# A change to a kernel

A Trainium2 kernel in raw Bass. Each change is traced through the code before it is run; then its result is given, and at the end why.

## The inputs

From the reference program:

~~~python
kernel_name = 'mk_conv_seq_d1_conv_nhwc192_r4_ff4c45'
~~~

The reference program's inputs, by name, type and shape:

~~~text
x: float32 [16, 56, 56, 48]
L0_conv_norm1_g: float32 [48]
L0_conv_norm1_b: float32 [48]
L0_conv_qkv_w: float32 [48, 144]
L0_conv_qkv_b: float32 [144]
L0_conv_rpb_table: float32 [169, 6]
L0_conv_proj_w: float32 [48, 48]
L0_conv_proj_b: float32 [48]
L0_conv_norm2_g: float32 [48]
L0_conv_norm2_b: float32 [48]
L0_conv_fc1_w: float32 [48, 192]
L0_conv_fc1_b: float32 [192]
L0_conv_fc2_w: float32 [192, 48]
L0_conv_fc2_b: float32 [48]
~~~

## The kernel

This version passes the check below. Parts that the changes do not touch are left out, as marked.

~~~python
import numpy as np
import concourse.bass as bass
from concourse import mybir
from contextlib import ExitStack
B, H, W, C = 16, 56, 56, 48
WS, SS, NH = 7, 3, 6
N = WS * WS
HD = C // NH
HID = 4 * C
NWX = W // WS
EPS = 1e-5
UW = 16
UNITS = B * (H // WS) * NWX // UW
EDGE = UNITS - UNITS // (H // WS)
TOK = UW * N
CH = 7
PT = TOK // CH
HALF = TOK // 2
PAIRS = UW // 2
G, HP = 2, 3
GP = 64
AP_ = GP + N
FULL = 128
# ... lines 24 to 29 stand in the diff
SX, SWT = 4096.0, 64.0
SQ = 16.0
SB = SQ * SQ
SM = 4096.0
SV = 64.0
SO = 256.0
LOGP = 8 * float(np.log(2.0))
WQ = 0
WK = FULL
WV = 2 * FULL
WF1 = WV + C
WF1B = WF1 + FULL
WP = WF1B + 2 * FULL
WCOLS = WP + C
HTOK = 4 * PT
GW = HTOK + FULL - PT
TLAG = 3
PLAG = 5
def exists(u):
    return not isinstance(u, int) or 0 <= u < UNITS
def done(u):
    return min(max(u + 1, 0), UNITS) if isinstance(u, int) else u + 1
def wait(engine, semaphore, value):
    if not (isinstance(value, int) and value <= 0):
        engine.wait_ge(semaphore, value)
def t_pair(t, slot):
# ... lines 56 to 61 stand in the diff
    return (4 * done(t) + (min(k, 4) if exists(t + 1) else 0) + done(t - 4) + (1 if k > 4 and exists(t - 3) else 0)
            + done(t - 1) + (1 if k > 5 and exists(t) else 0))
def swin_block_kernel(nc, x, weights, gains, shifts, w2, b2, rpb, headrow_d, grow_d, maskt, ident, onescol, out):
    f32, f16 = mybir.dt.float32, mybir.dt.float16
    ALU, ACT, AX = mybir.AluOpType, mybir.ActivationFunctionType, mybir.AxisListType
    ctx = ExitStack()
    with ctx:
        def sb(name, shape, dt, within=ctx):
            return within.enter_context(nc.sbuf_tensor(name, shape, dt))
        def sem(name):
            return ctx.enter_context(nc.semaphore(name))
        xres = sb("xres", [PT, UNITS, CH * C], f32)
        nmean = sb("nmean", [PT, CH], f32)
        xc = [sb(f"xc{i}", [PT, CH, C], f32) for i in range(2)]
        sq = sb("sq", [PT, CH, C], f32)
        ssum = sb("ssum", [PT, CH], f32)
        sqsum = sb("sqsum", [PT, CH], f32)
        var = sb("var", [PT, CH], f32)
        rstd = sb("rstd", [PT, CH], f32)
        mhalf = sb("mhalf", [PT, CH], f32)
        xn = sb("xn", [PT, CH, C], f32)
        xtok = sb("xtok", [PT, CH, FULL], f16)
        wh = sb("wh", [HL, WCOLS], f16)
        wl = sb("wl", [HL, WCOLS], f16)
        w2h = sb("w2h", [128, 3, C], f16)
        w2l = sb("w2l", [128, 3, C], f16)
        b2t = sb("b2t", [PT, C], f32)
        idt = sb("idt", [FULL, FULL], f16)
        banks = [ctx.enter_context(nc.psum_tensor(f"bank{i}", [128, 512], f32)) for i in range(7)]
        psT = ctx.enter_context(nc.psum_tensor("psT", [128, 1024], f16))
        lin, sc, st, po = banks[0], banks[1:3], banks[3:5], banks[5:7]
        s_x = [sem(f"x_loaded{i}") for i in range(2)]
        s_const = sem("constants_loaded")
        s_prep = sem("weights_prepared")
        s_prep_p = sem("shift_products")
        s_link = sem("preparation_chain")
# ... lines 98 to 103 left out
        s_pow = sem("rstd_ready")
        s_xn = sem("normalized")
        s_xhi = sem("x_high_ready")
        s_xlo = sem("x_low_ready")
        s_xtp = sem("x_transposed")
        s_xT = sem("xT_ready")
        s_lin = sem("lin_full")
        s_linfree = sem("lin_free")
# ... lines 112 to 119 stand in the diff
        s_mtp = sem("m_transposed")
        s_mT = sem("mT_ready")
        s_mrow = sem("m_rows_written")
        s_st = sem("tscores_full")
        s_exp = sem("probs_ready")
        s_pl = sem("probs_low_ready")
        s_pv = sem("pv_done")
        s_rsum = sem("rsum_ready")
# ... lines 128 to 130 left out
        s_otp = sem("o_transposed")
        s_OT = sem("OT_ready")
        s_pads = sem("mlp_pads_ready")
        s_h = sem("hidden_full")
        s_g = sem("gelu_ready")
        s_gl = sem("gelu_low_ready")
        s_x1b = sem("x1_with_bias")
# ... lines 138 to 144 stand in the diff
            nc.vector.tensor_reduce(ssum[:, :], x_of(u), AX.X, ALU.add).then_inc(s_sum, 1)
        def ln_mean(dve, n):
            dve.wait_ge(s_sum, n)
            nc.vector.tensor_scalar(nmean[:, :], ssum[:, :], -1.0 / C, None, ALU.mult).then_inc(s_mean, 1)
        def ln_centre(pool, u, par, n):
            wait(pool, s_xn, n - 2)
            pool.wait_ge(s_mean, n)
            nc.gpsimd.tensor_tensor(xc[par][:, :, :], x_of(u), nmean[:, :].unsqueeze(2).to_broadcast([PT, CH, C]),
                                    ALU.add).then_inc(s_xc, 1)
        def ln_square(act, par, n):
            wait(act, s_sqsum, n - 1)
            act.wait_ge(s_xc, n)
            nc.scalar.activation(sq[:, :, :], xc[par][:, :, :], ACT.Square).then_inc(s_sq, 1)
        def ln_sum_squares(dve, n):
            dve.wait_ge(s_sq, n)
            wait(dve, s_var, n - 1)
            nc.vector.tensor_reduce(sqsum[:, :], sq[:, :, :], AX.X, ALU.add).then_inc(s_sqsum, 1)
        def ln_variance(dve, n):
            dve.wait_ge(s_sqsum, n)
            nc.vector.tensor_scalar(var[:, :], sqsum[:, :], 1.0 / C, EPS, ALU.mult, ALU.add).then_inc(s_var, 1)
        def ln_rsqrt(pool, n):
            wait(pool, s_xn, n - 1)
            pool.wait_ge(s_var, n)
            nc.gpsimd.tensor_tensor(rstd[:, :], var[:, :], mhalf[:, :], ALU.pow).then_inc(s_pow, 1)
        def ln_scale(pool, par, n):
            wait(pool, s_xlo, n - 1)
            pool.wait_ge(s_pow, n + 1)
            nc.gpsimd.tensor_tensor(xn[:, :, :], xc[par][:, :, :], rstd[:, :].unsqueeze(2).to_broadcast([PT, CH, C]),
                                    ALU.mult).then_inc(s_xn, 1)
        def ln_high(act, n):
            act.wait_ge(s_xn, n)
            wait(act, s_xtp, n - 1)
            nc.scalar.activation(xtok[:, :, 0:C], xn[:, :, :], ACT.Copy, scale=SX).then_inc(s_xhi, 1)
        def ln_low(dve, n):
            dve.wait_ge(s_xhi, n)
            nc.vector.scalar_tensor_tensor(xtok[:, :, C:2 * C], xn[:, :, :], SX, xtok[:, :, 0:C],
                                           ALU.mult, ALU.subtract).then_inc(s_xlo, 1)
        def x_transposes(pe, n):
            pe.wait_ge(s_xlo, n)
            for c in range(CH):
                i = nc.tensor.transpose(psT[:, c * PT:(c + 1) * PT], xtok[:, c, :], idt[0:PT, 0:PT])
            i.then_inc(s_xtp, 1)
        actx = ExitStack()
        ctx.enter_context(actx)
# ... lines 189 to 194 stand in the diff
        rpb32 = sba("rpb32", [AP_, 2, COLS], f32)
        mask32 = sba("mask32", [AP_, 4, COLS], f32)
# ... lines 197 to 213 stand in the diff
        m16 = sba("m16", [AP_, FULL], f16)
        mT = sba("mT", [HP * UW, AP_], f16)
        p32 = [sba(f"p32_{i}", [AP_, 2, HP, N], f32) for i in range(4)]
        ph = [sba(f"ph{i}", [AP_, HP, 2, GP], f16) for i in range(4)]
        pl = [sba(f"pl{i}", [AP_, HP, 2, GP], f16) for i in range(4)]
        rsum = sba("rsum", [AP_, 2, 4 * HP * 2 * G], f32)
        on = sba("on", [AP_, PAIRS, C], f32)
        otok = sba("otok", [AP_, PAIRS, FULL], f16)
        OT = sba("OT", [HL, TOK + FULL - PT], f16)
        def v_src(w, g):
            return lin[w * GP:w * GP + N, 0:PAIRS * C].rearrange("p (a g d) -> p a g d", g=G, d=HD)[:, :, g, :]
        def v_dst(V, par, w, g):
            return V[par][g * GP:g * GP + N, w, :, :, g * CP:g * CP + HD].rearrange("p a h d -> p (a h) d")
# ... lines 227 to 242 left out
        def wrapped(u, late):
            return u >= EDGE if isinstance(u, int) else late
        block = actx.enter_context(nc.Block())
        @block.sync
        def _(sp):
            def load(u, par):
                wait(sp, s_x[par], 8 * (u - par))
# ... lines 250 to 271 stand in the diff
            nc.gpsimd.memset(mhalf[:, :], -0.5).then_inc(s_pow, 1)
            pool.wait_ge(s_pow, 1)
            def step(t, par, late):
                def low(u, p):
                    pool.wait_ge(s_exp, PAIRS * u + p + 1)
                    nc.gpsimd.tensor_tensor(pl[p % 4][:, :, :, 0:N].rearrange("p a w n -> p w a n"), p32[p % 4][:, :, :, :],
                                            ph[p % 4][:, :, :, 0:N].rearrange("p a w n -> p w a n"),
                                            ALU.subtract).then_inc(s_pl, 1)
                for s in range(PAIRS):
                    u, p = t_pair(t, s)
                    if exists(u):
                        low(u, p)
                    if exists(t + 2):
                        if s == 1:
                            ln_centre(pool, t + 2, par, t + 3)
                        if s == 3:
# ... lines 288 to 307 stand in the diff
        @block.scalar
# ... lines 309 to 319 stand in the diff
                    for w in range(2):
                        for g in range(G):
                            i = nc.scalar.activation(v_dst(Vh, par, w, g), v_src(w, g), ACT.Copy, scale=SV / (SX * SWT))
                    i.then_inc(s_vhigh, 1)
                def exp(u, p):
                    act.wait_ge(s_st, PAIRS * u + p + 1)
                    wait(act, s_pv, PAIRS * u + p - 3)
                    src = st[p % 2][0:AP_, 0:2 * COLS].rearrange("p (w a n) -> p w a n", w=2, n=N)
                    nc.scalar.activation(ph[p % 4][:, :, :, 0:N].rearrange("p a w n -> p w a n"), src, ACT.Exp,
                                         scale=1.0 / SB)
                    nc.scalar.activation(p32[p % 4][:, :, :, :], src, ACT.Exp, scale=1.0 / SB).then_inc(s_exp, 1)
                for s in range(PAIRS):
# ... lines 332 to 337 left out
                    u, p = t_pair(t, s)
                    if exists(u):
                        exp(u, p)
                    if exists(t - 3) and s == 1:
                        act.wait_ge(s_otp, done(t - 3))
                        nc.scalar.activation(OT[:, 0:TOK].rearrange("p (w n) -> p w n", n=N),
                                             psT[0:HL, :].rearrange("p (w n) -> p w n", n=GP)[:, :, 0:N],
# ... lines 345 to 355 stand in the diff
                    if exists(t + 2) and s == 7:
                        act.wait_ge(s_xtp, done(t + 2))
                        nc.scalar.activation(xT[par][:, :, 0:N], psT[0:HL, 0:TOK].rearrange("p (w n) -> p w n", n=N),
                                             ACT.Copy).then_inc(s_xT, 1)
            def prepare():
                act.wait_ge(s_prep, 1)
            attention_phase(act, step, prepare)
        @block.tensor
        def _(pe):
            pe.wait_ge(s_const, NCONST)
            nc.tensor.matmul(banks[0][0:HL, 0:WF1], shift[:, 0, :], w32[0:C, 0:WF1], start=True, stop=True).then_inc(s_prep_p, 1)
            nc.tensor.matmul(banks[1][0:HL, 0:WP - WF1], shift[:, 1, :], w32[0:C, WF1:WP], start=True, stop=True)\
              .then_inc(s_prep_p, 1)
            def step(t, par, late):
                def lin_free(k):
                    wait(pe, s_linfree, lin_at(t, k))
                def qk_piece(j):
                    col = (WK, WQ)[j // 2]
                    if j == 0:
                        pe.wait_ge(s_xT, done(t + 1))
                    lin_free(j)
                    tok = xT[1 - par][:, 8 * (j % 2):8 * (j % 2) + 8, 0:N]
                    nc.tensor.matmul(lin[:, 0:HALF], wh[:, col:col + FULL], tok, start=True, stop=False)
                    nc.tensor.matmul(lin[:, 0:HALF], wl[:, col:col + FULL], tok, start=False, stop=True).then_inc(s_lin, 1)
                def v_piece():
                    lin_free(5)
                    for p in range(PAIRS):
                        tok = xT[par][:, 2 * p:2 * p + 2, :].rearrange("p w n -> p (w n)")
                        dst = lin[:, p * C:(p + 1) * C]
                        nc.tensor.matmul(dst, tok, wh[:, WV:WV + C], start=True, stop=False)
                        i = nc.tensor.matmul(dst, tok, wl[:, WV:WV + C], start=False, stop=True)
                    i.then_inc(s_lin, 1)
                def bias_pair(bank, table, in_last_strip, p, start):
                    kind = 2 * in_last_strip
                    if p % 4 == 3:
                        src = table[:, kind:kind + 2, :]
                    else:
                        src = table[:, kind:kind + 1, :].to_broadcast([AP_, 2, COLS])
                    nc.tensor.matmul(bank[:, 0:2 * COLS].rearrange("p (w n) -> p w n", w=2), idt[0:AP_, :], src,
                                     start=start, stop=False, skip_group_check=True)
# ... lines 396 to 422 stand in the diff
                    if p == 0:
                        pe.wait_ge(s_linfree, lin_at(t, 0))
                    if p % 4 == 0:
                        wait(pe, s_norm, 2 * (u - 1) + p // 4 + 1)
                    for hp in range(HP):
                        at = (p % 4 * HP + hp) * 2 * G * CP
                        dst = po[p // 4][:, at:at + 2 * G * CP].rearrange("p (w n) -> p w n", w=2)
                        for k, (pr, v) in enumerate(((ph, Vh), (ph, Vl), (pl, Vh))):
                            i = nc.tensor.matmul(dst, pr[p % 4][:, hp, :, :].rearrange("p w n -> p (w n)"),
                                                 v[upar][:, :, p, hp, :], start=(k == 0), stop=(k == 2))
                    i.then_inc(s_pv, 1)
                for s in range(PAIRS):
# ... lines 435 to 437 left out
                    if s + 1 < PAIRS and exists(t):
                        scores(t, par, s + 1)
                    if s + 1 == PAIRS and exists(t + 1):
                        scores(t + 1, 1 - par, 0)
                    if exists(t - 1) and s == 0:
                        pe.wait_ge(s_m16, done(t - 1))
                        pe.wait_ge(s_xT, done(t + 1))
                        nc.tensor.transpose(psT[:, 0:AP_], m16[:, :], idt[0:AP_, 0:AP_]).then_inc(s_mtp, 1)
                    if exists(t - 3) and s == 1:
                        pe.wait_ge(s_olo, done(t - 3))
                        pe.wait_ge(s_mT, done(t - 1))
                        for k in range(PAIRS):
                            i = nc.tensor.transpose(psT[:, k * FULL:k * FULL + AP_], otok[:, k, :], idt[0:AP_, 0:AP_])
# ... lines 451 to 456 left out
                    if exists(t - 3) and s == 4:
                        pe.wait_ge(s_OT, done(t - 3))
                        lin_free(4)
                        for c in range(CH):
                            tok = OT[:, c * PT:c * PT + FULL]
                            dst = lin[:, c * C:(c + 1) * C]
                            nc.tensor.matmul(dst, tok, wh[:, WP:WP + C], start=True, stop=False)
                            i = nc.tensor.matmul(dst, tok, wl[:, WP:WP + C], start=False, stop=True)
# ... lines 465 to 467 left out
                    if exists(t + 2) and s == 7:
                        wait(pe, s_mT, done(t - 1))
                        wait(pe, s_OT, done(t - 3))
                        x_transposes(pe, t + 3)
            def prepare():
                pe.wait_ge(s_prep, 1)
            attention_phase(pe, step, prepare)
        @block.vector
        def _(dve):
            chain = [0]
            def link(i):
# ... lines 479 to 486 stand in the diff
            nc.vector.memset(xtok[:, :, HL:FULL], 0.0)
            nc.vector.memset(otok[:, :, 2 * C:HL], SO)
            nc.vector.memset(otok[:, :, HL:FULL], 0.0)
            nc.vector.memset(on[:, :, :], 0.0)
            nc.vector.memset(OT[:, TOK:TOK + FULL - PT], 0.0)
            for k in (*ph, *pl):
                nc.vector.memset(k[:, :, :, N:GP], 1.0)
            nc.vector.memset(m16[:, :], 0.0)
            flat = "p w n -> p (w n)"
# ... lines 496 to 511 stand in the diff
                    for w in range(2):
                        for g in range(G):
# ... lines 514 to 521 stand in the diff
                        wait(dve, s_m16, done(t - 1))
                    nc.vector.tensor_reduce(rowmax[:, 2 * p:2 * p + 2, :],
                                            sc[p % 2][0:AP_, 0:2 * COLS].rearrange("p (a n) -> p a n", n=N),
                                            AX.X, ALU.max).then_inc(s_max, 1)
                def invert_sums(b):
                    dve.wait_ge(s_pv, PAIRS * (t - 2) + 4 * b + 4)
                    sums = po[b][0:AP_, 0:4 * HP * 2 * G * CP].rearrange("p (a d) -> p a d", d=CP)[:, :, HD]
                    nc.vector.reciprocal(rsum[:, b, :], sums).then_inc(s_rsum, 1)
                def normalize(b):
                    dve.wait_ge(s_rsum, 2 * (t - 2) + b + 1)
                    for w in range(2):
                        r = slice(w * GP, w * GP + N)
                        o = po[b][r, 0:4 * HP * 2 * G * CP].rearrange("p (a w g d) -> p a w g d", w=2, g=G, d=CP)[:, :, w, :, :]
                        dst = on[r, 4 * b:4 * b + 4, :].rearrange("p a (h g d) -> p (a h) g d", g=G, d=HD)
                        rs = rsum[r, b, :].rearrange("p (a w g) -> p a w g", w=2, g=G)[:, :, w, :]
                        i = nc.vector.tensor_tensor(dst, o[:, :, :, 0:HD], rs.unsqueeze(3).to_broadcast([N, 4 * HP, G, HD]),
                                                    ALU.mult)
                    i.then_inc(s_norm, 1)
                for s in range(PAIRS):
# ... lines 541 to 547 left out
                    if exists(t):
                        rmax(s)
                    if exists(t + 2) and s == 0:
                        ln_mean(dve, t + 3)
                    if exists(t + 2) and s == 3:
                        ln_variance(dve, t + 3)
                    if exists(t + 1):
                        if s == 1 or s == 2:
# ... lines 556 to 571 stand in the diff
                        nc.vector.tensor_copy(mT[:, :], psT[0:HP * UW, 0:AP_]).then_inc(s_mT, 1)
                    if exists(t - 2) and s == 2:
                        normalize(0)
                    if exists(t - 3) and s == 5:
                        dve.wait_ge(s_lin, lin_at(t, 4) + 1)
                        y = lin[0:PT, 0:CH * C].rearrange("p (c n) -> p c n", n=C)
                        nc.vector.scalar_tensor_tensor(x_of(t - 3), y, 1.0 / (SO * SWT), x_of(t - 3),
# ... lines 579 to 591 stand in the diff
                        v_low()
                    if exists(t) and s == 7:
                        dve.wait_ge(s_max, PAIRS * done(t))
                        nc.vector.tensor_scalar(m16[:, 0:HP * UW].rearrange("p (a w) -> p a w", a=HP),
                                                rowmax[:, :, :].rearrange("p w a -> p a w"), -1.0 / SM, LOGP * SB / SM,
                                                ALU.mult, ALU.add).then_inc(s_m16, 1)
                    if exists(t - 2) and s == 7:
                        dve.wait_ge(s_ohi, done(t - 2))
                        nc.vector.tensor_tensor(otok[:, :, C:2 * C], on[:, :, :], otok[:, :, 0:C],
                                                ALU.subtract).then_inc(s_olo, 1)
            def prepare():
                dve.wait_ge(s_const, NCONST)
                dve.wait_ge(s_prep_p, 2)
                row = w32[2 * C:HL, :]
                link(nc.vector.tensor_tensor(row[:, 0:WF1], row[:, 0:WF1], banks[0][2 * C:HL, 0:WF1], ALU.add))
                link(nc.vector.tensor_tensor(row[:, WF1:WP], row[:, WF1:WP], banks[1][2 * C:HL, 0:WP - WF1], ALU.add))
# ... lines 608 to 616 stand in the diff
                for k, (hi, lo) in enumerate(((bs_h, None), (bt_h, bt_l))):
                    for a in range(4):
                        both = p32[a][:, 0, :, :].rearrange(f)
                        link(nc.vector.tensor_tensor(both, mask32[:, a, :], rpb32[:, k, :], ALU.add))
                        link(nc.vector.tensor_scalar(hi[:, a, :], both, SB, None, ALU.mult))
                        if lo is not None:
                            link(nc.vector.scalar_tensor_tensor(lo[:, a, :], both, SB, hi[:, a, :], ALU.mult, ALU.subtract))
                nc.vector.memset(rowmax[:, :, :], 0.0).then_inc(s_prep, 1)
            attention_phase(dve, step, prepare)
        actx.close()
        hT = [sb(f"hT{i}", [HL, TOK], f16) for i in range(2)]
        gel = sb("gel", [128, 3, HTOK], f32)
        gh = [sb(f"gh{i}", [128, 3, GW], f16) for i in range(2)]
        gl = [sb(f"gl{i}", [128, 3, GW], f16) for i in range(2)]
        ybuf = [sb(f"ybuf{i}", [PT, CH * C], f32) for i in range(2)]
# ... lines 632 to 639 left out
        block = ctx.enter_context(nc.Block())
        @block.sync
        def _(sp):
            def step(t, par):
                if exists(t - 1):
                    sp.wait_ge(s_yo, done(t - 1))
                    sp.dma_start(out[bass.ds(t - 1, 1), :, :].rearrange("u p n -> p (u n)"),
                                 ybuf[1 - par][:, :]).then_inc(s_store[1 - par], 16)
            mlp_phase(sp, step)
            for par in range(2):
                sp.wait_ge(s_store[par], 16 * UNITS // 2)
        @block.gpsimd
        def _(pool):
            def step(t, par):
# ... lines 654 to 659 left out
                if exists(t + 4):
                    nc.gpsimd.tensor_tensor(x_of(t + 4), x_of(t + 4), b2t[:, :].unsqueeze(1).to_broadcast([PT, CH, C]),
                                            ALU.add).then_inc(s_x1b, 1)
            mlp_phase(pool, step)
        @block.scalar
        def _(act):
            def step(t, par):
                def gelu(k):
                    act.wait_ge(s_h, 3 * t + k + 1)
                    wait(act, s_gl, 3 * (t - 1) + k + 1)
                    hb = banks[3 * par + k]
                    cols = HTOK if k == 0 else 3 * PT
                    if k == 0:
                        wait(act, s_y, t - 1)
                    for dst in (gh[par], gel):
                        i = nc.scalar.activation(dst[:, k, 0:cols], hb[:, 0:cols], ACT.Gelu, scale=1.0 / (SX * SWT))
                        if k == 2:
                            i = nc.scalar.activation(dst[0:64, k, cols:HTOK], hb[0:64, cols:HTOK], ACT.Gelu,
                                                     scale=1.0 / (SX * SWT))
# ... lines 679 to 686 left out
                if exists(t + 1):
                    act.wait_ge(s_xtp, n - 3)
                    nc.scalar.activation(hT[1 - par][:, :], psT[0:HL, 0:TOK], ACT.Copy).then_inc(s_xT, 1)
# ... lines 690 to 696 left out
        @block.tensor
        def _(pe):
            def step(t, par):
                if exists(t):
                    pe.wait_ge(s_xT, t + 1 + UNITS)
                    wait(pe, s_g, 3 * (t - 1))
                    for k in range(2):
                        lo, hi = (0, HTOK) if k == 0 else (HTOK, TOK)
                        dst = banks[3 * par + k][:, 0:hi - lo]
                        nc.tensor.matmul(dst, wh[:, WF1:WF1 + FULL], hT[par][:, lo:hi], start=True, stop=False)
                        nc.tensor.matmul(dst, wl[:, WF1:WF1 + FULL], hT[par][:, lo:hi], start=False, stop=True).then_inc(s_h, 1)
                    for k in range(2):
                        lo, hi = (0, HTOK) if k == 0 else (HTOK, TOK)
                        col = WF1B + k * FULL
                        for m, wt in enumerate((wh, wl)):
                            i = nc.tensor.matmul(banks[3 * par + 2][:, 0:hi - lo], wt[:, col:col + FULL], hT[par][:, lo:hi],
                                                 start=(k == 0 and m == 0), stop=(k == 1 and m == 1), skip_group_check=True)
                    i.then_inc(s_h, 1)
                if exists(t - 1):
                    pe.wait_ge(s_gl, 3 * t)
                    wait(pe, s_yo, t - 1)
                    for c in range(CH):
                        k, at = c // 4, (c % 4) * PT
                        dst = banks[6][:, c * C:(c + 1) * C]
                        terms = [(a[1 - par], r, wt, j) for r, j in ((k, 0), (2, 1 + k))
                                 for a, wt in ((gh, w2h), (gh, w2l), (gl, w2h))]
                        for m, (a, r, wt, j) in enumerate(terms):
                            i = nc.tensor.matmul(dst, a[:, r, at:at + FULL], wt[:, j, :], start=(m == 0), stop=(m == 5))
# ... lines 725 to 729 left out
        @block.vector
        def _(dve):
            nc.vector.memset(gel[64:128, 2, 3 * PT:HTOK], 0.0)
# ... lines 733 to 735 left out
            def step(t, par):
                def split(k):
                    dve.wait_ge(s_g, 3 * t + k + 1)
                    cols = 3 * PT if k == 1 else HTOK
                    nc.vector.tensor_tensor(gl[par][:, k, 0:cols], gel[:, k, 0:cols], gh[par][:, k, 0:cols],
                                            ALU.subtract).then_inc(s_gl, 1)
# ... lines 742 to 758 left out
                if exists(t - 1):
                    dve.wait_ge(s_y, done(t - 1))
                    dve.wait_ge(s_x1b, done(t - 1))
                    wait(dve, s_store[1 - par], 8 * (t - 1 - (1 - par)))
                    nc.vector.scalar_tensor_tensor(ybuf[1 - par][:, :].rearrange("p (c n) -> p c n", n=C),
                                                   banks[6][0:PT, 0:CH * C].rearrange("p (c n) -> p c n", n=C),
                                                   1.0 / SWT, x_of(t - 1), ALU.mult, ALU.add).then_inc(s_yo, 1)
            mlp_phase(dve, step)
def _windows(x):
    x = np.roll(x, (-SS, -SS), axis=(1, 2)).reshape(B, H // WS, WS, NWX, WS, C)
    x = x.transpose(1, 0, 3, 2, 4, 5).reshape(UNITS, CH, PT, C)
    return np.ascontiguousarray(x.transpose(0, 2, 1, 3)).reshape(UNITS, PT, CH * C)
def _image(y):
    y = y.reshape(UNITS, PT, CH, C).transpose(0, 2, 1, 3).reshape(H // WS, B, NWX, WS, WS, C)
    y = y.transpose(1, 0, 3, 2, 4, 5).reshape(B, H, W, C)
    return np.ascontiguousarray(np.roll(y, (SS, SS), axis=(1, 2)))
def _weights(qkv_w, qkv_b, proj_w, proj_b, fc1_w, fc1_b):
# ... lines 776 to 778 left out
    w = np.zeros((HL, WCOLS), np.float32)
    for k, at in enumerate((WQ, WK)):
        cols = qkv[:, k * C:(k + 1) * C].reshape(HL, HP, G, HD)
        for quadrant in range(4):
            c = at + quadrant * KQ
            w[:, c:c + KD] = cols[:, :, quadrant % 2, :].reshape(HL, KD)
    w[2 * C, WK + MROW:WK + MROW + G] = SM / SQ
    w[:, WV:WV + C] = qkv[:, 2 * C:3 * C]
# ... lines 787 to 789 left out
    w[:, WF1B + FULL + 64:WF1B + 2 * FULL] = fc1[:, 128:HID]
    w[:, WP:WP + C] = stack(proj_w, proj_b)
    return w
def _position_bias(table):
    i = np.arange(N)
    r, c = i // WS, i % WS
    at = (r[:, None] - r[None, :] + WS - 1) * (2 * WS - 1) + (c[:, None] - c[None, :] + WS - 1)
    out = np.zeros((AP_, 2, HP, N), np.float32)
    for g in range(G):
        for hp in range(HP):
            m = table[:, 2 * hp + g][at]
            out[g * GP:g * GP + N, 0, hp] = m
            out[g * GP:g * GP + N, 1, hp] = m.T
    return out.reshape(AP_, 2, COLS)
def _window_mask():
    out = np.zeros((AP_, 4, HP, N), np.float32)
    i = np.arange(N)
    for kind in range(4):
        row = (i // WS >= WS - SS) if kind // 2 else np.zeros(N, bool)
        col = (i % WS >= WS - SS) if kind % 2 else np.zeros(N, bool)
        region = 2 * row + col
        m = np.where(region[:, None] != region[None, :], -100.0, 0.0)
        for g in range(G):
            out[g * GP:g * GP + N, kind] = m[:, None, :]
    return out.reshape(AP_, 4, COLS)
def kernel(**inputs):
# ... lines 816 to 818 left out
    shifts = np.zeros((C, 2, HL), np.float32)
    shifts[:, 0, 2 * C] = p["norm1_b"]
    shifts[:, 1, 2 * C] = p["norm2_b"]
    gains = np.stack([np.concatenate([p[k]] * 2) for k in ("norm1_g", "norm2_g")], axis=1)
    headrow = np.zeros((FULL, HP), np.float32)
    grow = np.zeros((FULL, G), np.float32)
    for quadrant in range(4):
        for hp in range(HP):
# ... lines 827 to 830 left out
    w2 = np.zeros((128, 3, C), np.float32)
# ... lines 832 to 834 left out
    onescol = np.zeros((2, AP_, 2, PAIRS, HP, G, CP), np.float16)
# ... lines 836 to 858 left out
~~~

## The check

Each version is built for the chip and then run in the instruction-level simulator with its race detector on. The run must end, and the outputs must be finite and agree with the reference within bounds. A version can fail by a data race, a semaphore race, a deadlock, NaN or inf, wrong values, a read of memory that it has not written, or a refusal by the build. The simulator fills memory that was never written with NaN and refuses most reads of bytes that still belong to an earlier tile.

## Change 1, to the kernel above

~~~diff
--- before.py
+++ after.py
@@ -24,6 +24,10 @@
 KQ = 32
 KD = HP * HD
 MROW = KQ + KD
+HEADS = HP * G
+LOW = HD * HEADS
+ROWS = LOW + HD * HEADS
+TROW = ROWS
 HL = 2 * C + 1
 COLS = HP * N
 CP = HD + 1
@@ -56,6 +60,8 @@
     return (t - 1, slot - TLAG) if slot >= TLAG else (t - 2, slot - TLAG + PAIRS)
 def v_pair(t, slot):
     return (t - 1, slot - PLAG) if slot >= PLAG else (t - 2, slot - PLAG + PAIRS)
+def blocks_of(u, par):
+    return 8 * HP * (u - par) + 16 * HP
 def lin_at(t, k):
     if not isinstance(t, int):
         return 6 * t + 1 + k
@@ -112,8 +118,10 @@
         s_high = sem("qk_high_ready")
         s_vhigh = sem("v_high_ready")
         s_sb = sem("score_operands_ready")
-        s_tb = sem("tscore_operands_ready")
-        s_qbh = sem("q_low_blocks_ready")
+        s_tb = [sem(f"tscore_operands_ready{i}") for i in range(2)]
+        s_qg = sem("q_blocks_ready")
+        s_kg = sem("k_blocks_ready")
+        s_vz = sem("v_blocks_cleared")
         s_s = sem("scores_full")
         s_max = sem("rowmax_ready")
         s_m16 = sem("m16_ready")
@@ -138,7 +146,7 @@
         s_y = sem("y_full")
         s_yo = sem("y_ready")
         s_store = [sem(f"stored{i}") for i in range(2)]
-        NCONST = 16 * 14
+        NCONST = 16 * 10
         def x_of(u):
             return xres[:, bass.ds(u, 1), :].rearrange("p u (c n) -> p (u c) n", n=C)
         def ln_sum(dve, u):
@@ -189,6 +197,7 @@
         def sba(name, shape, dt):
             return sb(name, shape, dt, actx)
         w32 = sba("w32", [HL, WCOLS], f32)
+        wqk = sba("wqk", [HL, 2, FULL], f32)
         gain = sba("gain", [2 * C, 2], f32)
         shift = sba("shift", [C, 2, HL], f32)
         w2f = sba("w2f", [128, 3, C], f32)
@@ -197,17 +206,16 @@
         bs_h = sba("bs_h", [AP_, 4, COLS], f16)
         bt_h = sba("bt_h", [AP_, 4, COLS], f16)
         bt_l = sba("bt_l", [AP_, 4, COLS], f16)
-        headrow = sba("headrow", [FULL, HP], f32)
+        lorow = sba("lorow", [FULL, 1], f32)
         grow = sba("grow", [FULL, G], f32)
         xT = [sba(f"xT{i}", [HL, UW, GP], f16) for i in range(2)]
-        QA = [sba(f"QA{i}", [FULL, UW, N], f16) for i in range(2)]
-        KA = [sba(f"KA{i}", [FULL, UW, N], f16) for i in range(2)]
-        QB = [sba(f"QB{i}", [FULL, UW, N], f16) for i in range(2)]
+        QAB = [sba(f"QAB{i}", [FULL, 2, UW, GP], f16) for i in range(2)]
+        KA = [sba(f"KA{i}", [FULL, UW, GP], f16) for i in range(2)]
+        KM = sba("KM", [FULL, UW, N], f16)
         QAg = [sba(f"QAg{i}", [FULL, UW, G, GP], f16) for i in range(2)]
-        KAh = [sba(f"KAh{i}", [FULL, HP, UW, N], f16) for i in range(2)]
+        KAh = [sba(f"KAh{i}", [FULL, HP, UW, GP], f16) for i in range(2)]
         KAg = [sba(f"KAg{i}", [FULL, UW, G, GP], f16) for i in range(2)]
-        QAh = [sba(f"QAh{i}", [FULL, HP, UW, N], f16) for i in range(2)]
-        QBh = [sba(f"QBh{i}", [FULL, HP, UW, N], f16) for i in range(2)]
+        Qh = [sba(f"Qh{i}", [FULL, 2, HP, UW, GP], f16) for i in range(2)]
         Vh = [sba(f"Vh{i}", [AP_, 2, PAIRS, HP, G * CP], f16) for i in range(2)]
         Vl = [sba(f"Vl{i}", [AP_, 2, PAIRS, HP, G * CP], f16) for i in range(2)]
         rowmax = sba("rowmax", [AP_, UW, HP], f32)
@@ -250,22 +258,32 @@
                 sp.dma_start(xres[:, bass.ds(u, 1), :], x[bass.ds(u, 1), :, :].rearrange("u p n -> p u n")).then_inc(s_x[par], 16)
             for u in range(2):
                 load(u, u % 2)
-            for dst, src in ((w32, weights), (gain, gains), (shift, shifts), (w2f, w2), (b2t, b2), (rpb32, rpb),
-                             (mask32, maskt), (idt, ident), (headrow, headrow_d), (grow, grow_d), (Vh[0], onescol[0]),
-                             (Vh[1], onescol[0]), (Vl[0], onescol[1]), (Vl[1], onescol[1])):
-                sp.dma_start(dst[:], src).then_inc(s_const, 16)
+            for dst, src in ((w32, weights), (gain, gains), (shift, shifts), (idt, ident),  (w2f, w2), (b2t, b2),
+                             (rpb32[0:PT], rpb[0:PT]), (rpb32[PT:AP_], rpb[PT:AP_]),
+                             (mask32[0:PT], maskt[0:PT]), (mask32[PT:AP_], maskt[PT:AP_])):
+                sp.dma_start(dst[:] if dst in (w32, gain, shift, idt, w2f, b2t) else dst, src).then_inc(s_const, 16)
             load(2, 0)
             def step(t, par, late):
+                new = 1 - par
                 if exists(t + 5) and not late:
                     load(t + 5, 1 - par)
                 if isinstance(t, int) and t == EDGE + 1:
                     load(t + 6, par)
                 if exists(t - 1):
                     sp.wait_ge(s_mT, done(t - 1))
-                    sp.wait_ge(s_qbh, done(t - 1))
                     for g in range(G):
-                        sp.dma_start(QBh[1 - par][MROW + g:MROW + g + 1, :, :, :].rearrange("o a w n -> o (a w) n"),
+                        sp.dma_start(Qh[new][TROW + g:TROW + g + 1, 1, :, :, 0:N].rearrange("o a w n -> o (a w) n"),
                                      mT[:, g * GP:g * GP + N]).then_inc(s_mrow, 16)
+                if exists(t + 1):
+                    sp.wait_ge(s_linfree, lin_at(t, 1) + 1)
+                    for hp in range(HP):
+                        sp.dma_start(KAh[new][hp:ROWS:HP, hp, :, :], KA[new][hp:ROWS:HP, :, :]).then_inc(s_sb, 16)
+                if exists(t):
+                    wait(sp, s_st, PAIRS * done(t - 2))
+                    if not exists(t + 1):
+                        sp.wait_ge(s_linfree, lin_at(t - 1, 3) + 1)
+                    for hp in range(HP):
+                        sp.dma_start(Qh[par][hp:ROWS:HP, :, hp, :, :], QAB[par][hp:ROWS:HP, :, :, :]).then_inc(s_tb[par], 16)
             attention_phase(sp, step, None)
         @block.gpsimd
         def _(pool):
@@ -288,20 +306,6 @@
                             ln_rsqrt(pool, t + 3)
                         if s == 4:
                             ln_scale(pool, par, t + 3)
-                    if exists(t) and s >= 5:
-                        hp = s - 5
-                        dst, src = QBh[par][:, hp, :, :], QB[par]
-                        lo = 0
-                        if hp == 0:
-                            pool.wait_ge(s_linfree, lin_at(t, 0))
-                            nc.gpsimd.tensor_tensor(dst[:, 0, :], src[:, 0, :], headrow[:, 0:1].to_broadcast([FULL, N]),
-                                                    ALU.mult)
-                            lo = 1
-                        i = nc.gpsimd.tensor_scalar(dst[:, lo:UW, :].rearrange("p w n -> p (w n)"),
-                                                    src[:, lo:UW, :].rearrange("p w n -> p (w n)"),
-                                                    headrow[:, hp:hp + 1], 1.0, ALU.mult, ALU.mult)
-                        if hp == HP - 1:
-                            i.then_inc(s_qbh, 1)
             def prepare():
                 pool.wait_ge(s_prep, 1)
             attention_phase(pool, step, prepare)
@@ -309,11 +313,20 @@
         def _(act):
             def step(t, par, late):
                 def qk_high(j):
-                    dst = (KA, QA)[j // 2][1 - par][:, 8 * (j % 2):8 * (j % 2) + 8, :].rearrange("p w n -> p (w n)")
+                    new, piece = 1 - par, slice(8 * (j % 2), 8 * (j % 2) + 8)
+                    src = lin[:, 0:HALF].rearrange("p (w n) -> p w n", n=N)
                     act.wait_ge(s_lin, lin_at(t, j) + 1)
-                    if j == 0:
-                        wait(act, s_tb, 4 * done(t - 1))
-                    nc.scalar.activation(dst, lin[:, 0:HALF], ACT.Copy, scale=SQ / (SX * SWT)).then_inc(s_high, 1)
+                    if j < 2:
+                        wait(act, s_linfree, lin_at(t - 1, j) + 1 if exists(t) else 0)
+                        nc.scalar.activation(KM[:, piece, :], src, ACT.Copy, scale=lorow[:, 0:1]).then_inc(s_high, 1)
+                    else:
+                        if j == 2:
+                            wait(act, s_qg, done(t))
+                            if exists(t - 1):
+                                act.wait_ge(s_tb[new], blocks_of(t - 1, new))
+                            wait(act, s_sb, 16 * HP * done(t - 1))
+                        nc.scalar.activation(QAB[new][:, 0, piece, 0:N], src, ACT.Copy,
+                                             scale=SQ / (SX * SWT)).then_inc(s_high, 1)
                 def v_high():
                     act.wait_ge(s_lin, lin_at(t, 5) + 1)
                     wait(act, s_pv, PAIRS * done(t - 2))
@@ -345,11 +358,6 @@
                                              ACT.Copy).then_inc(s_OT, 1)
                     if exists(t + 2) and s == 2:
                         ln_square(act, par, t + 3)
-                    if exists(t) and s in (3, 4):
-                        if s == 3:
-                            wait(act, s_st, PAIRS * done(t - 2))
-                        nc.scalar.activation(QAh[par][:, s - 2, :, :], QA[par][:, :, :], ACT.Copy,
-                                             scale=headrow[:, s - 2:s - 1]).then_inc(s_tb, 1)
                     if exists(t - 2) and s == 6:
                         act.wait_ge(s_norm, 2 * done(t - 2))
                         nc.scalar.activation(otok[:, :, 0:C], on[:, :, :], ACT.Copy).then_inc(s_ohi, 1)
@@ -396,27 +404,29 @@
                 def scores(u, upar, p):
                     bank = sc[p % 2]
                     if p == 0:
-                        pe.wait_ge(s_sb, done(u))
+                        pe.wait_ge(s_sb, 16 * HP * done(u))
+                        pe.wait_ge(s_qg, done(u))
                     wait(pe, s_max, PAIRS * u + p - 1)
                     bias_pair(bank, bs_h, wrapped(u, late), p, True)
                     for w in range(2):
                         i = nc.tensor.matmul(bank[:, w * COLS:(w + 1) * COLS],
                                              QAg[upar][:, 2 * p + w, :, :].rearrange("p g n -> p (g n)"),
-                                             KAh[upar][:, :, 2 * p + w, :], start=False, stop=True, skip_group_check=True)
+                                             KAh[upar][:, :, 2 * p + w, 0:N], start=False, stop=True, skip_group_check=True)
                     i.then_inc(s_s, 1)
                 def t_scores(u, upar, p):
                     bank = st[p % 2]
                     if p == 0:
-                        pe.wait_ge(s_tb, 4 * done(u))
+                        pe.wait_ge(s_tb[upar], blocks_of(u, upar))
+                        pe.wait_ge(s_kg, done(u))
                         pe.wait_ge(s_mrow, 16 * G * done(u))
                     wait(pe, s_exp, PAIRS * u + p - 1)
                     bias_pair(bank, bt_h, wrapped(u, late), p, True)
                     bias_pair(bank, bt_l, wrapped(u, late), p, False)
                     for w in range(2):
-                        for q in (QAh, QBh):
+                        for level in range(2):
                             i = nc.tensor.matmul(bank[:, w * COLS:(w + 1) * COLS],
                                                  KAg[upar][:, 2 * p + w, :, :].rearrange("p g n -> p (g n)"),
-                                                 q[upar][:, :, 2 * p + w, :], start=False, stop=True, skip_group_check=True)
+                                                 Qh[upar][:, level, :, 2 * p + w, 0:N], start=False, stop=True, skip_group_check=True)
                     i.then_inc(s_st, 1)
                 def pv(u, upar, p):
                     pe.wait_ge(s_pl, PAIRS * u + p + 1)
@@ -479,8 +489,19 @@
                 chain[0] += 1
                 i.then_inc(s_link, 1)
                 dve.wait_ge(s_link, chain[0])
-            for k in (*QAg, *KAg):
+            for k in (*QAB, *QAg, *KAh, *KAg):
                 nc.vector.memset(k[:, :, :, :], 0.0)
+            for k in KA:
+                nc.vector.memset(k[:, :, :], 0.0)
+            for k in Qh:
+                nc.vector.memset(k[:, :, :, :, :], 0.0)
+            for k in (*Vh, *Vl):
+                i = nc.vector.memset(k[:, :, :, :, :], 0.0)
+            i.then_inc(s_vz, 1)
+            dve.wait_ge(s_vz, 1)
+            for k in Vh:
+                for g in range(G):
+                    nc.vector.memset(k[g * GP:g * GP + N, :, :, :, g * CP + HD], SV / SO)
             for k in xT:
                 nc.vector.memset(k[:, :, :], 0.0)
             nc.vector.memset(xtok[:, :, 2 * C:HL], SX)
@@ -496,16 +517,22 @@
             def step(t, par, late):
                 new = 1 - par
                 def k_low(j):
+                    piece = slice(8 * j, 8 * j + 8)
                     dve.wait_ge(s_high, 4 * done(t) + j + 1)
-                    part = KA[new][GP:FULL, 8 * j:8 * j + 8, :].rearrange(flat)
-                    nc.vector.scalar_tensor_tensor(part, lin[GP:FULL, 0:HALF], SQ / (SX * SWT), part,
-                                                   ALU.mult, ALU.subtract).then_inc(s_linfree, 1)
+                    if j == 0:
+                        wait(dve, s_kg, done(t - 1))
+                        if exists(t - 1):
+                            dve.wait_ge(s_tb[new], blocks_of(t - 1, new))
+                        wait(dve, s_sb, 16 * HP * done(t - 1))
+                    nc.vector.scalar_tensor_tensor(KA[new][:, piece, 0:N], lin[:, 0:HALF].rearrange("p (w n) -> p w n", n=N),
+                                                   SQ / (SX * SWT), KM[:, piece, :], ALU.mult,
+                                                   ALU.subtract).then_inc(s_linfree, 1)
                 def q_low(j):
+                    piece = slice(8 * j, 8 * j + 8)
                     dve.wait_ge(s_high, 4 * done(t) + j + 3)
-                    if j == 0:
-                        wait(dve, s_qbh, done(t - 1))
-                    nc.vector.scalar_tensor_tensor(QB[new][:, 8 * j:8 * j + 8, :].rearrange(flat), lin[:, 0:HALF],
-                                                   SQ / (SX * SWT), QA[new][:, 8 * j:8 * j + 8, :].rearrange(flat),
+                    nc.vector.scalar_tensor_tensor(QAB[new][:, 1, piece, 0:N],
+                                                   lin[:, 0:HALF].rearrange("p (w n) -> p w n", n=N),
+                                                   SQ / (SX * SWT), QAB[new][:, 0, piece, 0:N],
                                                    ALU.mult, ALU.subtract).then_inc(s_linfree, 1)
                 def v_low():
                     dve.wait_ge(s_vhigh, done(t))
@@ -514,8 +541,8 @@
                             i = nc.vector.scalar_tensor_tensor(v_dst(Vl, par, w, g), v_src(w, g), SV / (SX * SWT),
                                                                v_dst(Vh, par, w, g), ALU.mult, ALU.subtract)
                     i.then_inc(s_linfree, 1)
-                def blocks(dst, src, rows, k):
-                    return nc.vector.tensor_scalar(dst, src[:, :, :], rows[:, k:k + 1], None, ALU.mult)
+                def block(dst, src, g):
+                    return nc.vector.tensor_scalar(dst[:, :, g, 0:N + 1], src[:, :, 0:N + 1], grow[:, g:g + 1], None, ALU.mult)
                 def rmax(p):
                     dve.wait_ge(s_s, PAIRS * t + p + 1)
                     if p == 0:
@@ -556,16 +583,12 @@
                             k_low(s - 1)
                         if s == 3 or s == 4:
                             q_low(s - 3)
-                        if s == 3:
-                            dve.wait_ge(s_linfree, lin_at(t, 1) + 1)
-                            for hp in (0, 1):
-                                blocks(KAh[new][:, hp, :, :], KA[new], headrow, hp)
                         if s == 4:
-                            blocks(KAh[new][:, 2, :, :], KA[new], headrow, 2)
+                            wait(dve, s_s, PAIRS * done(t - 1))
                             dve.wait_ge(s_high, 4 * done(t + 1))
                             for g in range(G):
-                                i = blocks(QAg[new][:, :, g, 0:N], QA[new], grow, g)
-                            i.then_inc(s_sb, 1)
+                                i = block(QAg[new], QAB[new][:, 0], g)
+                            i.then_inc(s_qg, 1)
                     if exists(t - 1) and s == 0:
                         dve.wait_ge(s_mtp, done(t - 1))
                         wait(dve, s_mrow, 16 * G * done(t - 2))
@@ -579,13 +602,12 @@
                                                        ALU.mult, ALU.add).then_inc(s_linfree, 1)
                     if exists(t) and s == 5:
                         wait(dve, s_st, PAIRS * done(t - 2))
+                        dve.wait_ge(s_linfree, lin_at(t - 1, 1) + 1)
                         for g in range(G):
-                            i = blocks(KAg[par][:, :, g, 0:N], KA[par], grow, g)
-                        i.then_inc(s_tb, 1)
+                            i = block(KAg[par], KA[par], g)
+                        i.then_inc(s_kg, 1)
                     if exists(t - 2) and s == 6:
                         normalize(1)
-                    if exists(t) and s == 6:
-                        blocks(QAh[par][:, 0, :, :], QA[par], headrow, 0).then_inc(s_tb, 1)
                     if exists(t + 2) and s == 7:
                         ln_low(dve, t + 3)
                     if exists(t) and s == 7:
@@ -608,9 +630,26 @@
                 link(nc.vector.tensor_scalar(w32[0:2 * C, 0:WF1], w32[0:2 * C, 0:WF1], gain[:, 0:1], None, ALU.mult))
                 link(nc.vector.tensor_scalar(w32[0:2 * C, WF1:WP], w32[0:2 * C, WF1:WP], gain[:, 1:2], None, ALU.mult))
                 link(nc.vector.tensor_scalar(w32[:, WQ:WQ + FULL], w32[:, WQ:WQ + FULL], float(HD ** -0.5), None, ALU.mult))
-                link(nc.vector.tensor_scalar(wh[:, :], w32[:, :], SWT, None, ALU.mult))
-                link(nc.vector.scalar_tensor_tensor(wl[:, :], w32[:, :], SWT, wh[:, :], ALU.mult, ALU.subtract))
+                link(nc.vector.memset(wqk[:, :, :], 0.0))
+                link(nc.vector.memset(wqk[2 * C:HL, 1, TROW:TROW + G], SM / SQ))
+                for j in range(HEADS):
+                    at = j % G * KQ + j % HP * HD
+                    for half in range(2):
+                        first = half * LOW + j
+                        i = nc.vector.tensor_copy(wqk[:, :, first:first + HEADS * (HD - 1) + 1:HEADS],
+                                                  w32[:, WQ:WV].rearrange("p (a n) -> p a n", a=2)[:, :, at:at + HD])
+                link(i)
+                link(nc.vector.tensor_scalar(wh[:, WQ:WV], wqk[:, :, :].rearrange("p a n -> p (a n)"), SWT, None, ALU.mult))
+                link(nc.vector.scalar_tensor_tensor(wl[:, WQ:WV], wqk[:, :, :].rearrange("p a n -> p (a n)"), SWT, wh[:, WQ:WV],
+                                                    ALU.mult, ALU.subtract))
+                link(nc.vector.tensor_scalar(wh[:, WV:WCOLS], w32[:, WV:WCOLS], SWT, None, ALU.mult))
+                link(nc.vector.scalar_tensor_tensor(wl[:, WV:WCOLS], w32[:, WV:WCOLS], SWT, wh[:, WV:WCOLS],
+                                                    ALU.mult, ALU.subtract))
                 link(nc.vector.tensor_scalar(w2h[:, :, :], w2f[:, :, :], SWT, None, ALU.mult))
+                link(nc.vector.tensor_reduce(lorow[:, :], idt[:, LOW:ROWS], AX.X, ALU.add))
+                link(nc.vector.tensor_scalar(lorow[:, :], lorow[:, :], SQ / (SX * SWT), None, ALU.mult))
+                for g in range(G):
+                    nc.vector.tensor_reduce(grow[:, g:g + 1], idt[:, g:FULL:G], AX.X, ALU.add)
                 f = "p a n -> p (a n)"
                 link(nc.vector.scalar_tensor_tensor(w2l[:, :, :].rearrange(f), w2f[:, :, :].rearrange(f), SWT,
                                                     w2h[:, :, :].rearrange(f), ALU.mult, ALU.subtract))
~~~

### Trace

Step 1. The hunks in order.
- Constants: HEADS=6, LOW=48, ROWS=96, TROW=96; `blocks_of` added.
- Semaphores: `s_tb` becomes a pair; `s_qg`, `s_kg`, `s_vz` added, `s_qbh` gone.
- NCONST goes from 14·16 to 10·16.
- Buffers: `wqk`, `lorow`, `QAB`, `KM`, `Qh` added; `KA` and `KAh` padded to GP; `headrow`, `QA`, `QB`, `QAh`, `QBh` gone.
- SP: shorter constant list, m rows into `Qh`, head blocks `KAh` and `Qh` by DMA.
- Pool: QBh blocks removed. ACT: K high goes to `KM`, Q high to `QAB`; QAh blocks removed.
- PE: new waits and operands.
- DVE: new memsets, `k_low`, `q_low`, `block`, weight permutation, `lorow` and `grow` from `idt`.

Step 2. Constants. The list holds w32, gain, shift, idt, w2f, b2t and four halves: ten DMAs, 160 = NCONST. PT=112 and AP_=113, so the halves cover 112 rows and 1 row. Nothing is missed.

Step 3. Does SBUF still fit? Removed bytes per partition: QA, QB, KA 9408, the three head-block pairs 28224, headrow 12, together 37644. Added: QAB 8192, KA 4096, KM 1568, KAh 12288, Qh 24576, wqk 1024, lorow 4, together 51748. Growth is 14104. The printed tensors sum to 97320 outside `actx` (xres alone 64·336·4=86016) and 107598 inside, 204918 in all. The Trainium skill gives about 208 KiB usable. The margin is about 7,900 bytes, more than alignment padding of some sixty tensors takes.

Step 4. Is the row layout right? `first = half * LOW + j`, stride 6, puts channel d of head j in row half·48+6d+j. Since 6 and 48 divide by 2 and 3, row%2 is g and row%3 is hp. The source `at = j % G * KQ + j % HP * HD` is quadrant g, slot hp, and 2·hp+g versus j only names the same (g,hp) pair. For j=5: g=1, hp=2, at=48, columns 48..55, inside quadrant 1. `wqk` last column is 48+5+42=95, below TROW. The slice `first:first+43:6` gives 8 entries. `grow[:, g]` sums `idt[:, g:FULL:G]`, which is 1 on rows of parity g; rows 96 and 97 thus select g=0 and g=1. `hp:ROWS:HP` gives 32 rows.

Step 5. Values. `lorow` is 2^-14 on rows 48..95, else 0. KM therefore holds K high there and 0 elsewhere. `k_low` gives K high in rows 0..47 and K low in rows 48..95. Row 96+g gives 4096·(256·64)·2^-14=4096=SM. Q has both halves equal, so Q high meets K high plus K low, and level 1 adds Q low. `KAh` keeps rows 96.. at zero from its memset; `KAg` carries SM on row 96+g only for its g, and `Qh` level 1 row TROW+g carries mT. Level 0 there stays zero. The sums agree with the old form.

Step 6. V blocks. Zero, wait on `s_vz`, then `SV / SO`=0.25 at column g·9+8 for rows g·64..+48. The `on` quotient is then 64·o/(0.25·sum)=256·o=SO scaled, matching `1.0 / (SO * SWT)`. The lines that built onescol are left out, but the scale closes on the printed code.

Step 7. Are operands legal? Partition steps of 3 occur only in SP DMAs, in dim 0, which the skill says is where the DGE takes the partition; compute operands step one row. `k_low` has one PSUM input, `lin`, and KM and KA start at partition 0. `lorow` is a [128,1] scale for a 128-row ACT read. `wqk[2 * C:HL, ...]` starts at 96. The five-index memsets have at most four free dims, which the 4-D layout holds. `block` reads columns 0..49; column 49 is zero from the KA and QAB memsets.

Step 8. KM reuse. ACT at step t waits `lin_at(t - 1, j) + 1`. For t=0 that is 1 and 2, the `k_low` of step −1. For t=10 it is 6·9+1+j+1=56+j, again after `k_low(j)` of step 9. Old KM is read before it is rewritten.

Step 9. KA and KAh. SP at step t waits `lin_at(t, 1) + 1`; at t=−1 that is 2, both K pieces. KA[new] at step t last served unit t−1: `k_low(0)` waits `s_kg` ≥ t and `s_sb` ≥ 48t. KAh[new] was last read by scores(t−1), and DVE passed `rmax` for all its pairs in step t−1 before this increment, so the write follows those matmuls. KAg waits `s_st` 8(t−1), all of unit t−2.

Step 10. Can `s_sb` be met by the wrong DMAs? Unit t+2's DMAs are issued after `k_low(1)` of step t+1, which follows `rmax(0)` of unit t+1, hence scores(t+1,0), hence `s_sb` ≥ 48(t+2). Each unit's 48 are in before the next begins.

Step 11. `s_tb`. `blocks_of(par,par)`=48, two units later 96, 48 each, matching three DMAs. The next issue on one parity waits `s_st` of that unit's t_scores, which waited the count. Unit t's source QAB is complete: `lin_at(t, 1) + 1` exceeds `lin_at(t - 1, 3) + 1`; at t=63, where the first wait is absent, the second is explicit.

Step 12. QAB reuse. ACT at j=2 waits `s_qg` ≥ t+1 and `s_tb[new]` of unit t−1, so the QAg blocks and the Qh DMAs have read it; `q_low` follows by `s_high`. QAg is rewritten after `s_s` 8t.

Step 13. The m rows lost the `s_qbh` wait. Qh[new] for unit t−1 was last read by t_scores(t−3); SP at step t−1 already waited `s_st` 8(t−2), which is that unit's end. Rows 96 and 97 are disjoint from the block DMAs' rows below 96.

Step 14. Deadlock? SP in step t needs mT at DVE s=0, `k_low(1)` at s=2, then t_scores(t−2,7) at PE slot 2. PE asks KAh of t+1 only at slot 7, and Qh of t at slot 3 of step t+1. DVE `k_low(0)` asks Qh of t−1, issued in step t−1. ACT's place for `qk_high` is left out, but its waits lie in step t−1. No cycle appears.

Step 15. Preparation order. `grow` reduces carry no link, but later linked operations and the last `s_prep` increment come between them and their first use many instructions on. SP has no prepare, yet its first touch of KAh and Qh follows `s_linfree` increments or `s_mT`, made by DVE after the memsets.

Step 16. Nothing found fails. The riskiest access is the SP DMA into `Qh` from `QAB`, closed by `wait(sp, s_st, PAIRS * done(t - 2))` with the `s_linfree` waits. The forecast is a pass; remaining doubt lies in the strided-partition DMAs and the left-out loop lines.

Verdict before the run: it passes the check (chance of passing: 80 in 100).

### Result

The version passed the check. It also gave the right result on a Trainium2 chip.

## Why change 1 passed

A near version failed with a data race:

~~~text
RaceCondition: Single-core race (core 0)
WRITE(wqk) without proper synchronization with prior op WRITE(wqk) which is DVE instruction #48, but this WRITE is only synchronized with DVE instructions through #47.
Prior Instruction I-4983 : DVE Memset wait:S[preparation_chain]>=5 out=[dt.float32@wqk_set:[[256, 97], [1, 256]]] mode=Const constant=0 
Current Instruction I-4984 : DVE Memset out=[dt.float32@wqk_set+24818:[[256, 1], [1, 2]]] mode=Const constant=1132462080  update:S[preparation_chain]++1
~~~

From that version to this one (the hunks that bear on the fault; 7 others are left out):

~~~diff
--- before.py
+++ after.py
@@ -627,5 +631,5 @@
                 link(nc.vector.tensor_scalar(w32[0:2 * C, WF1:WP], w32[0:2 * C, WF1:WP], gain[:, 1:2], None, ALU.mult))
                 link(nc.vector.tensor_scalar(w32[:, WQ:WQ + FULL], w32[:, WQ:WQ + FULL], float(HD ** -0.5), None, ALU.mult))
-                nc.vector.memset(wqk[:, :, :], 0.0)
+                link(nc.vector.memset(wqk[:, :, :], 0.0))
                 link(nc.vector.memset(wqk[2 * C:HL, 1, TROW:TROW + G], SM / SQ))
                 for j in range(HEADS):
~~~

Most easily broken is the filling of `wqk`. Its zero memset covers all 97 rows and 256 columns. The next DVE instruction writes `SM / SQ` into row 96 of those same bytes, and then the `tensor_copy` loop overwrites more of them. In this version, `link(nc.vector.memset(wqk[:, :, :], 0.0))` increments `s_link`, and DVE waits on that count before it goes on, so the later writes are ordered after the zeros.

The near version had that memset bare. Its message names exactly this pair: I-4983, the memset over `[[256, 97], [1, 256]]` waiting on `preparation_chain` at 5 (the five `link` calls above it), and I-4984 at offset 24818 = 96·256 + 128 + 114. That is `wqk[2 * C:HL, 1, TROW:TROW + G]` with the near version's `TROW` of 114, and 1132462080 is the bit pattern of 256.0. Only the added `link` orders the pair; the near version's other `TROW` only moves the column, still inside the zeroed range.

The rule comes from the message: program order on DVE alone does not order two writes of the same bytes. The skill measures stale same-engine read-after-write on trn2; it gives no write-after-write case, so harm on a chip from the near version is not run. The passing version was right on the chip.

The trace in hindsight. No single step decided it: the buffer-reuse steps 8 to 13 hold, and the space total of step 3 recounts to 204918 bytes with about 7,900 spare. One clause is false: step 14 says that the waits of `qk_high` lie in step t−1, but `act.wait_ge(s_lin, lin_at(t, j) + 1)` waits for the matmuls of step t itself; the finding of no cycle still holds. The gap is the ordering inside preparation. Step 4 checks the layout of `wqk` and step 7 its start at 96, but neither asks what orders the zero memset before the row memset and the copies. Step 15 treats only the `grow` reduces and SP's first touch of `KAh` and `Qh`. So the line that the near version broke was never closed. Steps 6 and 14 rest partly on left-out lines: the onescol construction, and the slots at which t_scores and `qk_high` are called. The pass settles the doubt about strided-partition DMAs and shows no deadlock.

To carry over. When a change adds a clear followed by partial writes of the same buffer on the Vector engine, look for the semaphore wait between the clear and the first overlapping write; being on one queue did not satisfy the race detector here.
